# A change to a kernel

A Trainium2 kernel in raw Bass. Each change is traced through the code before it is run; then its result is given, and at the end why.

## The inputs

From the reference program:

~~~python
kernel_name = 'mk_decoder_preln_d1_seqx_r4_3ccc3a'
~~~

The reference program's inputs, by name, type and shape:

~~~text
x: float32 [16, 128, 1024]
ctx_4096: float32 [16, 128, 1024]
L0_attn_w_q_down: float32 [1024, 384]
L0_attn_w_q_up_nope: float32 [384, 4096]
L0_attn_w_q_up_rope: float32 [384, 2048]
L0_attn_w_kv_down: float32 [1024, 128]
L0_attn_w_k_rope: float32 [1024, 64]
L0_attn_w_uk: float32 [4096, 128]
L0_attn_w_uv: float32 [4096, 128]
L0_attn_w_out: float32 [4096, 1024]
L0_ffn_k0: bool [1024, 1024]
L0_ffn_s0: float32 []
L0_ffn_k1: bool [1024, 1024]
L0_ffn_s1: float32 []
L0_ffn_k2: bool [1024, 1024]
L0_ffn_s2: float32 []
~~~

## The kernel

This version passes the check below. Parts that the changes do not touch are left out, as marked.

~~~python
from contextlib import ExitStack
import numpy as np
import concourse.bass as bass
from concourse import mybir
F32 = mybir.dt.float32
F32R = mybir.dt.float32r
U8 = mybir.dt.uint8
I32 = mybir.dt.int32
ACT = mybir.ActivationFunctionType
ALU = mybir.AluOpType
AX_X = mybir.AxisListType.X
P = 128
BATCHES, SEQ, D = 16, 128, 1024
TOKENS = BATCHES * SEQ
KT = D // P
HEADS, QL, KVL, DN, DR, DV = 32, 384, 128, 128, 64, 128
QT = QL // P
# ... lines 18 to 20 left out
PAIR = 2
CH = 512
CHUNKS = TOKENS // CH
BPC = CH // SEQ
GROUPS = 2
CPG = CHUNKS // GROUPS
BPG = BATCHES // GROUPS
EPS = 1e-5
SCORE_SCALE = float(1.0 / np.sqrt(np.float32(DN + DR)))
# ... lines 30 to 38 stand in the diff
def three_passes(pe, out, w_hi, w_lo, x_hi, x_lo, first, last):
    pe.matmul(out, w_hi, x_hi, start=first, stop=False)
    pe.matmul(out, w_hi, x_lo, start=False, stop=False)
    return pe.matmul(out, w_lo, x_hi, start=False, stop=last)
def decoder(nc, a, scratch, out_d):
    x, w_down, w_heads, w_rope, context, signs, consts = (
        a["x"], a["w_down"], a["w_heads"], a["w_rope"], a["context"], a["signs"], a)
    tok_d, wabs_d, wvo_d, wqr_d, parts_d, x1_d, x2_d = scratch
    STEPS, UNITS, ROPES = 8, 4, CPG
    LAYERS, HID = 3, 2 * KT
    COLUMNS, LAST_COLUMNS = ((0, CH), (CH, D)), ((0, CH), (CH, CH + CH // 2), (CH + CH // 2, D))
    PARTS = 2 * PAIR
# ... lines 51 to 86 left out
    WQR_W, WABS_W, WVO_W = QT * 2 * P, PAIR * QL, PAIR * D
    USES_PREPARED, USES_OPENING, USES_FULL, USES_SWITCH, USES_LATER = 8, 10, 24, 14, 12
    ctx = ExitStack()
    with ctx:
        TABLES, HOME, ALL = 0, 2688, 212832
        first_byte = 16512
        ctx.enter_context(nc.sbuf_tensor("arena", [P, ALL], U8))
        def at(offset, name, shape, dt=F32):
            return nc.alloc_sbuf_tensor_at(name, shape, dt, offset=first_byte + offset)
        def home(offset, name, shape, dt=F32):
            return at(HOME + offset, name, shape, dt)
        ident, mask, cos, sin = (at(TABLES + 512 * i, name, [P, SEQ]) for i, name in enumerate(
            ("at_ident", "at_mask", "at_cos", "at_sin")))
        row_stats = at(TABLES + 2560, "at_row_stats", [P, 3, 2, PARTS])
        nmax, sums, rsum = ([row_stats[:, j, i] for i in range(2)] for j in range(3))
# ... lines 102 to 114 stand in the diff
        pT_hi = home(161792, "at_pT_hi", [P, CH], F32R)
        pT_lo = home(163840, "at_pT_lo", [P, CH], F32R)
        val_hi = [home(165888 + 2048 * i, f"at_val_hi{i}", [P, CH], F32R) for i in range(2)]
        val_lo = [home(169984 + 2048 * i, f"at_val_lo{i}", [P, CH], F32R) for i in range(2)]
        qrope1 = home(174080, "at_qrope1", [P, QUAD, CH], F32R)
        wvo1 = home(182272, "at_wvo1", [P, 2, WVO_W], F32R)
        ring = [home(200928 + 4 * ITEM_B * i, f"ab_raw{i}", [P, ITEM_B]) for i in range(2)]
# ... lines 122 to 124 left out
        wvo, qlat, qrope = [wvo0, wvo1], [qlat0, qlat1], [qrope0, qrope1]
# ... lines 126 to 140 left out
        kv_raw = home(198656, "pj_kv_raw", [P, CH])
# ... lines 142 to 172 left out
        def bank(name):
            return ctx.enter_context(nc.psum_tensor(name, [P, CH], F32))
        def sem(name):
            return ctx.enter_context(nc.semaphore(name))
        qbank = [bank(f"at_qbank{i}") for i in range(2)]
        score = ctx.enter_context(nc.psum_tensor("at_score", [P, PARTS, 2, SEQ], F32))
        turned, value = bank("at_turned"), bank("at_value")
        outb = [bank(f"at_out{i}") for i in range(2)]
        down = [score[:, 2 * i:2 * i + 2].rearrange("p a b s -> p (a b s)") for i in range(2)] + [
            turned[:], value[:], outb[0][:]]
        prep_turned = outb[1]
        cr_turned, cr_out = qbank, [turned, value]
        cr_score, cr_pT = score[:, 0, 0], score[:, 2, 0]
        cr_out_last = down[0]
        ff_turned, ff_lin, ff_out = outb, qbank, [turned, value]
# ... lines 188 to 197 left out
        tok_hi, tok_lo = sem("pj_tok_hi"), sem("pj_tok_lo")
        kr_hi, kr_lo = sem("pj_kr_hi"), sem("pj_kr_lo")
        k_sin_done, rot_ready = sem("pj_k_sin_done"), sem("pj_rot_ready")
        cq_out = [sem(f"pj_cq_out{c}") for c in range(CPG)]
        key_out = [sem(f"pj_key_out{c}") for c in range(CPG)]
        ring_in = [sem(f"ab_ring_in{i}") for i in range(2)]
        ab_mm, ab_hi = sem("ab_mm"), sem("ab_hi")
        wabs_out, wvo_out, wabs_in, wvo_in = ([sem(f"at_{n}{p}") for p in range(2)] for n in (
            "wabs_out", "wvo_out", "wabs_in", "wvo_in"))
        wqr_raw_in, wqr_hi, wqr_lo, wqr_out, wqr_in = (sem(f"at_wqr_{n}") for n in ("raw_in", "hi", "lo", "out", "in"))
# ... lines 208 to 214 stand in the diff
        max_ready, exp_ready = sem("at_max_ready"), sem("at_exp_ready")
        rsum_ready, probs_ready = sem("at_rsum_ready"), sem("at_probs_ready")
        turn_ready, pT_hi_done, pT_lo_done = sem("at_turn_ready"), sem("at_pT_hi_done"), sem("at_pT_lo_done")
        value_ready, val_hi_done, val_lo_done = (sem(f"at_{n}") for n in ("value_ready", "val_hi_done", "val_lo_done"))
        out_ready, added = sem("at_out_ready"), sem("at_added")
        cr_x_in, cr_key_in, cr_value_in = ([sem(f"cr_{n}{i}") for i in range(4)] for n in ("x_in", "key_in", "value_in"))
        cr_mv_done, cr_var_done, cr_rstd_done, cr_shift_done = (sem(f"cr_{n}") for n in (
# ... lines 222 to 242 left out
        def place(s):
            return s // 2 % 2, s // UNITS % CPG
# ... lines 245 to 265 left out
        def out_of(i, m):
            return kv_raw if m == 3 else (outs if i < N - 1 else outs_last)[min(m, 3)]
# ... lines 268 to 271 left out
        x1_chunks = x1_d.rearrange("(c b p) d -> c p b d", c=CPG, p=P)
# ... lines 273 to 316 left out
        def _(sp):
            def load_pair(q, pair, i):
                sp.dma_start(ring[i][:, 0:2 * ITEM_A].rearrange("p (h n) -> p h n", h=2),
                             w_heads[q][:, 2 * pair:2 * pair + 2, 0:ITEM_A]).then_inc(ring_in[i], 16)
# ... lines 321 to 327 left out
            def relayout_out(m, c):
                sp.wait_ge(rope_lo, 2 * (ROPES * m + c + 1))
                sp.dma_start(parts_d[c], as_f32(rope_parts[:])).then_inc(parts_out[c], 16)
            def relayout_in(m, c):
                sp.wait_ge(parts_out[c], 16 * (m + 1))
                of = parts_d[c].rearrange("(h p) j n -> j p h n", h=QUAD)
                for j in range(4):
# ... lines 335 to 340 stand in the diff
                sp.dma_start(x1_chunks[c], acc[:, BPC * c:BPC * (c + 1), :]).then_inc(x1_out[c], 16)
            def store_wabs(q, p, uses):
                sp.wait_ge(q_taken, uses)
                sp.dma_start(wabs_d[q][:, p], as_f32(wabs[p][:]).rearrange("p a n -> p (a n)")).then_inc(wabs_out[p], 16)
            def store_wvo(q, p, uses):
                sp.wait_ge(q_taken, uses)
                sp.dma_start(wvo_d[q][:, p], as_f32(wvo[p][:]).rearrange("p a n -> p (a n)")).then_inc(wvo_out[p], 16)
            def store_wqr(q):
                sp.wait_ge(wqr_lo, q + 1)
                sp.dma_start(wqr_d[q], as_f32(wqr[:]).rearrange("p a n -> p (a n)")).then_inc(wqr_out, 16)
            def load_wabs(q, p):
                sp.dma_start(as_f32(wabs[p][:]).rearrange("p a n -> p (a n)"), wabs_d[q][:, p]).then_inc(wabs_in[p], 16)
            def load_wvo(q, p):
                sp.dma_start(as_f32(wvo[p][:]).rearrange("p a n -> p (a n)"), wvo_d[q][:, p]).then_inc(wvo_in[p], 16)
            def load_wqr(q):
                sp.dma_start(as_f32(wqr[:]).rearrange("p a n -> p (a n)"), wqr_d[q]).then_inc(wqr_in, 16)
# ... lines 357 to 371 left out
            def preparation():
# ... lines 373 to 390 left out
                load_w_turned(1)
                load_turned(1, 1)
                for to, name in ((mask, "mask"), (cos, "cos"), (sin, "sin")):
                    sp.dma_start(to[:], consts[name]).then_inc(const_in, 16)
                for p in range(2):
                    sp.sem_inc(wabs_out[p], 16)
                    sp.sem_inc(wvo_out[p], 16)
# ... lines 398 to 410 stand in the diff
                load_pair(0, 1, 1)
                load_turned(1, 2)
                load_x_tile(1, 2)
                load_x_tile(1, 3)
                load_turned(1, 3)
                load_turned(2, 0)
# ... lines 417 to 428 left out
                sp.wait_ge(ab_mm, 4)
                load_head(0, 1, 1)
                store_wabs(0, 1, 4)
                load_turned(3, 0)
                store_queries(1)
                load_turned(3, 1)
                load_turned(3, 2)
                store_keys(1)
                sp.wait_ge(cq_out[1], 16)
                sp.wait_ge(key_out[1], 16)
                for t in range(BPC):
                    load_x_tile(3, t)
                load_raw_rope(0)
                sp.wait_ge(ab_mm, 6)
                load_head(0, 2, 0)
                load_turned(3, 3)
                sp.wait_ge(ab_mm, 8)
                load_head(0, 3, 1)
                store_wvo(0, 0, 8)
# ... lines 448 to 477 left out
                relayout_out(q + 1, 1)
                store_wvo(q + 1, 0, uses + USE["full"][6] + 3)
            def switch_quad(m):
                relayout_in(m, 1)
                sp.wait_ge(wqr_out, 16 * (QUADS + 1))
                sp.wait_ge(rope_mm, 2 * ROPES * (m + 1))
                load_wqr(0)
                for c in range(CPG):
# ... lines 486 to 504 stand in the diff
                store_x1(0, 0)
# ... lines 506 to 512 stand in the diff
                load_wvo(0, 0)
                sp.wait_ge(value_ready, STEPS * m + 8)
                load_tokens(1, KV_HI, KR_HI, kv_in)
                relayout(m + 1, 1)
                sp.wait_ge(wvo_out[1], 16 * (QUADS + 1))
                sp.wait_ge(out_ready, 4 * (STEPS * m + 8))
# ... lines 519 to 521 left out
            def later_quad(m, q1, first=False):
# ... lines 523 to 527 left out
                sp.wait_ge(ql_mm, PAIR * (UNITS * m + 3))
                load_wabs(q1, 0)
                sp.wait_ge(ql_mm, PAIR * (UNITS * m + 4))
# ... lines 531 to 558 left out
            sp.wait_ge(ql_mm, PAIR * (UNITS * LAST + 2))
# ... lines 560 to 610 left out
            for t in range(BPC):
                for n, (lo, hi) in enumerate(COLUMNS if t < BPC - 1 else LAST_COLUMNS):
                    cols = slice(lo, hi)
                    sp.wait_ge(ff_summed, 2 * (BPC * c + t) + n + 1)
                    sp.dma_start(out_chunks[c][:, t, cols], ff_x[c % 2][:, t, cols]).then_inc(y_out[c % 2], 16)
# ... lines 616 to 618 left out
        def _(pe):
# ... lines 620 to 636 left out
            def turn_kv(i):
                pe.wait_ge(scaled, 5 * i + 4)
                pe.wait_ge(prep_turn_hi, hi_at["r", i] + 1)
                for b in range(BPC):
                    ins = pe.transpose(prep_turned[:, b * P:(b + 1) * P], kv_raw[:, b * P:(b + 1) * P], ident[:])
                ins.then_inc(prep_turn_ready, 1)
            def project(i, m, k):
# ... lines 644 to 651 left out
                if m == 0 and s < 2:
                    cols = slice(0, P)
                    pe.wait_ge(prep_turn_hi, hi_at["x", s] + 1)
                    pe.matmul(down[0], w_hi[:, k, cols], x_hi, start=k == 0, stop=False)
                    pe.matmul(down[0], w_lo[:, k, cols], x_hi, start=False, stop=False)
                    pe.wait_ge(prep_turn_taken, lo_at["x", s] + 1)
                    ins = pe.matmul(down[0], w_hi[:, k, cols], x_lo, start=False, stop=False)
                elif m < 4:
                    cols = slice(m * P, (m + 1) * P)
                    ins = three_passes(pe, down[m], w_hi[:, k, cols], w_lo[:, k, cols], x_hi, x_lo,
# ... lines 662 to 672 left out
            def absorb_pair(i, use, taken):
                for h in range(2):
                    if not (isinstance(taken, int) and taken + h <= 0):
                        pe.wait_ge(q_taken, taken + h)
                    at = h * ITEM_A
                    for k in range(QT):
                        ins = pe.matmul(qbank[(use + h) % 2][:, k * P:(k + 1) * P],
# ... lines 680 to 682 left out
            def absorb_head(i, use, taken):
                for n in range(2):
                    pe.wait_ge(q_taken, taken + n)
                    pe.matmul(qbank[(use + n) % 2][:], ring[i][:, 0:DV], ring[i][:, DV + n * CH:DV + (n + 1) * CH],
                              start=True, stop=True).then_inc(ab_mm, 1)
            def absorb_half(m, s, n, i, use, taken):
                pe.wait_ge(w_lo_done, cuts(m, s, n))
                pe.wait_ge(q_taken, taken)
                low = ring_low[i]
                three_passes(pe, qbank[use % 2][:], uv_hi[:], low[:, 0:DV], proj_hi[:],
                             low[:, DV + n * CH:DV + (n + 1) * CH], True, True).then_inc(ab_mm, 1)
            def latent(u, h, use, taken):
                pair, c = place(2 * u)
                pe.wait_ge(q_taken, taken)
                for k in range(QT):
                    cols = slice(h * QL + k * P, h * QL + (k + 1) * P)
                    ins = three_passes(pe, qbank[use % 2][:], wabs[pair][:, 0, cols], wabs[pair][:, 1, cols],
                                       tok[:, c, CQ_HI + k * CH:CQ_HI + (k + 1) * CH],
                                       tok[:, c, CQ_LO + k * CH:CQ_LO + (k + 1) * CH], k == 0, k == QT - 1)
                ins.then_inc(ql_mm, 1)
            def rope_half(c, half, use, taken):
                pe.wait_ge(q_taken, taken)
                for k in range(QT):
                    cols = slice((2 * k + half) * P, (2 * k + half + 1) * P)
                    ins = three_passes(pe, qbank[use % 2][:], wqr[:, 0, cols], wqr[:, 1, cols],
                                       tok[:, c, CQ_HI + k * CH:CQ_HI + (k + 1) * CH],
                                       tok[:, c, CQ_LO + k * CH:CQ_LO + (k + 1) * CH], k == 0, k == QT - 1)
# ... lines 710 to 713 left out
            def scores(m, s, group, taken):
                pair, c = place(s)
                u = s // 2
                if not (isinstance(m, int) and STEPS * m + s == 0):
                    pe.wait_ge(score_taken, STEPS * m + s)
                pe.wait_ge(q_taken, taken)
                if s % UNITS == 0:
                    if group:
                        pe.wait_ge(key_in[c], 2 * 16)
                    pe.wait_ge(qrope_in[c], 64 * (m + s // STEPS + 1))
# ... lines 724 to 740 stand in the diff
                for j in range(PARTS):
                    ins = pe.transpose(turned[:, j * SEQ:(j + 1) * SEQ], probs[s % 2][:, j, :], ident[:])
                ins.then_inc(turn_ready, 1)
            def values(m, s, group):
                _, c = place(s)
                if group:
                    pe.wait_ge(kv_in[c], 16)
                elif s == UNITS:
                    pe.wait_ge(prep_turn_taken, lo_at["kv", N - 1] + 1)
                pe.wait_ge(pT_lo_done, STEPS * m + s + 1)
                for bl in range(2):
                    cols = batch_cols(s, bl)
                    at = slice(bl * PAIR * SEQ, (bl + 1) * PAIR * SEQ)
                    ins = three_passes(pe, value[:, at], tok[:, c, KV_HI + cols.start:KV_HI + cols.stop],
                                       tok[:, c, KV_LO + cols.start:KV_LO + cols.stop],
                                       pT_hi[:, at], pT_lo[:, at], True, True)
                ins.then_inc(value_ready, 1)
            def output(m, s, bl):
                pair, _ = place(s)
                for n in range(2):
                    pe.wait_ge(added, 4 * (STEPS * m + s) + 2 * bl + n + 1)
                    for h in range(PAIR):
                        at = slice((bl * PAIR + h) * SEQ, (bl * PAIR + h + 1) * SEQ)
                        cols = slice(h * D + n * CH, h * D + (n + 1) * CH)
                        ins = three_passes(pe, outb[n][:], val_hi[s % 2][:, at], val_lo[s % 2][:, at],
                                           wvo[pair][:, 0, cols], wvo[pair][:, 1, cols],
                                           h == 0, h == PAIR - 1)
                    ins.then_inc(out_ready, 1)
            def preparation():
                pe.wait_ge(eps_set, 1)
                for n in (CH, CH, CH // 2):
                    pe.matmul(qbank[1][:, 0:n], kv_raw[:, 0:P], kv_raw[:, 0:n], start=True, stop=True)
                first = USES_PREPARED
                for i in range(N):
                    for k in range(KT if i < N - 1 else KT - 2):
# ... lines 776 to 783 left out
                        if beside := BESIDE.get((i, k)):
# ... lines 785 to 791 left out
                            elif what == "rope":
                                pe.wait_ge(wqr_lo, 1)
                                pe.wait_ge(tok_lo, 4 * (N - 2) + QT)
# ... lines 795 to 800 left out
            def opening():
                first = USES_PREPARED
                pe.wait_ge(down_taken, taken(N - 1, 1))
                pe.wait_ge(tok_lo, 4 * (N - 1))
# ... lines 805 to 811 left out
                pe.wait_ge(tok_lo, 4 * (N - 1) + QT)
# ... lines 813 to 818 left out
            def slot(m, s, end, kind, first):
# ... lines 820 to 825 left out
                pair, _ = place(s)
                if kind in ("full", "switch"):
                    pe.wait_ge(q_taken, first + (use[0] + 3 if pair else -3))
                elif s in (0, 2):
                    pe.wait_ge(wvo_in[pair], 16 * (m - QUADS + 1))
                output(m, s, 0)
                u = s // 2 + 2
                if u < end // 2:
                    taken = use[s] - 1
                    if kind in ("switch", "later") and u >= UNITS and s % 2 == 0:
                        pe.wait_ge(wabs_in[place(2 * u)[0]], 16 * (m - QUADS + 2))
                        if kind == "switch":
                            pe.wait_ge(cq_in[place(2 * u)[1]], 16)
# ... lines 839 to 843 left out
                part = absorbed(kind, s)
                if part and part[0] == "B":
                    absorb_half(m, s, 0, (AHEAD + part[3]) % 2, use[s] + 1, first + use[s])
                output(m, s, 1)
                if s in ROPE_AT and end > STEPS:
                    if kind == "full":
                        pe.wait_ge(wqr_lo, m + 2)
                    else:
                        pe.wait_ge(wqr_in, 16 * (m - QUADS + 2))
                        if kind == "switch":
                            pe.wait_ge(cq_in[ROPE_AT[s]], 16)
                    rope(ROPE_AT[s], use[s] + 1, first + use[s])
                if part:
                    what, _, _, at = part
# ... lines 858 to 863 left out
            def cross_turn(b):
                pe.wait_ge(cr_hn_ready, b + 1)
                if b == 0:
                    pe.wait_ge(q_taken, first_use_later(LAST) + len(USE["last"]))
# ... lines 868 to 994 left out
        def _(act):
            def cut_w_down(j):
                rows = PIECES[j]
                act.wait_ge(w_in[j], 16)
                act.activation(w_hi[:, rows, 0:WC], w_raw[:, rows, :], ACT.Copy).then_inc(w_hi_done, 1)
# ... lines 1000 to 1002 left out
            def take_spread(of, i):
# ... lines 1004 to 1006 left out
                act.activation((means if of == "m" else rdevs)[:], prep_turned[:], ACT.Copy).then_inc(prep_turn_hi, 1)
            def cut_x(s):
# ... lines 1009 to 1019 left out
                act.activation(hT_hi[:, s % SLICES, :], xt[:, s % KT, :], ACT.Copy).then_inc(prep_turn_hi, 1)
            def sum_weights(m):
                act.wait_ge(wt_in[m // 3], 16)
                act.activation(w_turned[:, m, :], w_turned[:, m, :], ACT.Copy, scale=-1.0,
                               accum_out=w_sum[:, m:m + 1]).then_inc(w_sum_done, 1)
            def query(i, m):
                act.wait_ge(scaled, 5 * i + m + 1)
                act.activation(tok[:, i % CPG, CQ_HI + m * CH:CQ_HI + (m + 1) * CH], out_of(i, m)[:],
                               ACT.Copy).then_inc(tok_hi, 1)
            def keys(i):
# ... lines 1030 to 1036 stand in the diff
                    act.wait_ge(cq_out[i % CPG], 16)
                for m in range(QT):
                    query(i, m)
            def rope_keys(i):
                act.wait_ge(rot_ready, i + 1)
                act.activation(tok[0:DR, i % CPG, KR_HI:KR_HI + CH], rot_of(i)[:], ACT.Copy)
                act.activation(tok[DR:P, i % CPG, KR_HI:KR_HI + CH], rot_of(i)[:], ACT.Copy).then_inc(kr_hi, 1)
            def kv_values(i):
                act.wait_ge(prep_turn_ready, turn_at["kv", i] + 1)
                act.activation(tok[:, i % CPG, KV_HI:KV_HI + CH], prep_turned[:], ACT.Copy).then_inc(prep_turn_hi, 1)
            def take_pair(p, use, part):
                for h in range(2):
                    act.wait_ge(ab_mm, part + h + 1)
                    act.activation(wabs[p][:, 0, h * QL:(h + 1) * QL], qbank[(use + h) % 2][:, 0:QL],
                                   ACT.Copy).then_inc(ab_hi, 1)
            def take_head(h, use, part):
                for n in range(2):
                    at = h % 2 * D + n * CH
                    act.wait_ge(ab_mm, part + n + 1)
                    act.activation(wvo[h // 2][:, 0, at:at + CH], qbank[(use + n) % 2][:], ACT.Copy).then_inc(ab_hi, 1)
            def cut_half(n, i, part):
                act.wait_ge(ab_mm, part + n)
                if n == 0:
                    act.activation(uv_hi[:], ring[i][:, 0:DV], ACT.Copy)
# ... lines 1061 to 1067 stand in the diff
                    act.wait_ge(parts_out[1 - c], moved)
                for half in range(2):
                    act.wait_ge(rope_sum, 2 * at + half + 1)
                    act.activation(rope_parts[:, half, :], rope_tmp[:, 2 * half, :], ACT.Copy).then_inc(rope_hi, 1)
            def exps(m, s):
                i = s % 2
                act.wait_ge(max_ready, STEPS * m + s + 1)
# ... lines 1075 to 1078 left out
            def turn(m, s):
                act.wait_ge(turn_ready, STEPS * m + s + 1)
                act.activation(pT_hi[:], turned[:], ACT.Copy).then_inc(pT_hi_done, 1)
            def values(m, s):
                act.wait_ge(value_ready, STEPS * m + s + 1)
                act.activation(val_hi[s % 2][:], value[:], ACT.Copy).then_inc(val_hi_done, 1)
            def preparation():
# ... lines 1086 to 1093 left out
                for i in range(N):
                    for k in range(KT):
# ... lines 1096 to 1108 left out
                        if k == 3 and i:
                            rope_keys(i - 1)
                        if k == 2 and i:
                            keys(i - 1)
                            kv_values(i - 1)
                        if (i, k) == (N - 1, 0):
                            act.wait_ge(wqr_raw_in, 16)
                            act.activation(wqr[:, 0], wqr_raw, ACT.Copy).then_inc(wqr_hi, 1)
# ... lines 1117 to 1139 left out
            def opening():
                first = USES_PREPARED
                keys(N - 1)
# ... lines 1143 to 1151 left out
            def slot(m, s, end, kind, first):
# ... lines 1153 to 1155 left out
                part = absorbed(kind, s)
                if part:
                    what, h, ahead, at = part
                    i, count = (AHEAD + at) % 2, 2 * (AHEAD + ITEMS * m + at)
                if part and what == "B":
                    act.wait_ge(ring_in[i], 16 * (ITEMS // 2 * m + (AHEAD + at) // 2 + 1))
                    if opens(m, s):
                        act.wait_ge(tok_lo, 4 * N)
# ... lines 1164 to 1170 left out
                if opens(m, s, 1):
                    rope_keys(N - 1)
                if part and what == "B":
# ... lines 1174 to 1177 left out
                if part:
# ... lines 1179 to 1187 left out
                if s == 0 and kind == "full":
                    act.wait_ge(wqr_raw_in, 16 * (m + 2))
                    act.wait_ge(wqr_out, 16 * (m + 2))
                    act.activation(wqr[:, 0], wqr_raw, ACT.Copy).then_inc(wqr_hi, 1)
# ... lines 1192 to 1197 left out
            def cross_turn(b):
                if b >= 2:
                    act.wait_ge(cr_score_ready, b - 1)
                for half in range(2):
                    act.wait_ge(cr_turn_ready, 2 * b + half + 1)
                    act.activation(cr_qT[b % 2][:, half * 4:half * 4 + 4, :],
                                   cr_turned[half][:].rearrange("p (k s) -> p k s", k=4),
                                   ACT.Copy).then_inc(cr_turn_taken, 1)
# ... lines 1206 to 1209 left out
            def cross_probs(b):
# ... lines 1211 to 1213 left out
                act.activation(cr_weights[b % 2][:], cr_pT, ACT.Copy).then_inc(cr_pT_taken, 1)
            def feed_turn(c, t, half):
                act.wait_ge(ff_turn_ready, 2 * BPC * c + 2 * t + half + 1)
                act.activation(act_hi[c % 2][half][:, :, t * P:(t + 1) * P],
                               ff_turned[half][:].rearrange("p (k s) -> p k s", k=4), ACT.Copy).then_inc(ff_turn_hi, 1)
# ... lines 1219 to 1244 left out
            def feed_hidden(c, layer):
                to = (c + layer + 1) % 2
                for m in range(KT):
# ... lines 1248 to 1254 left out
                    act.activation(act_hi[to][m // 4][:, m % 4, :], hid[:, m % 2, :], ACT.Copy).then_inc(hid_hi, 1)
# ... lines 1256 to 1278 left out
        def _(pool):
            def cut_w_down(j):
                rows = PIECES[j]
                pool.wait_ge(w_hi_done, j + 1)
                pool.tensor_tensor(w_lo[:, rows, :], w_raw[:, rows, 0:4 * P], as_f32(w_hi[:, rows, 0:4 * P]),
                                   ALU.subtract).then_inc(w_lo_done, 1)
                pool.tensor_tensor(w_hi[:, rows, WC:5 * P], w_raw[:, rows, 4 * P:WC], as_f32(w_hi[:, rows, 4 * P:WC]),
                                   ALU.subtract).then_inc(w_lo_done, 1)
            def scale_outputs(i, which):
                pool.wait_ge(prep_turn_hi, hi_at["r", i] + 1)
                for m in which:
# ... lines 1290 to 1292 left out
                    pool.tensor_tensor(of, of, rdevs[0:rows], ALU.mult).then_inc(scaled, 1)
            def query(i, m):
                c = i % CPG
                pool.wait_ge(tok_hi, 4 * i + m + 1)
                pool.tensor_tensor(tok[:, c, CQ_LO + m * CH:CQ_LO + (m + 1) * CH], out_of(i, m)[:],
                                   as_f32(tok[:, c, CQ_HI + m * CH:CQ_HI + (m + 1) * CH]),
                                   ALU.subtract).then_inc(tok_lo, 1)
# ... lines 1300 to 1302 left out
            def rope_keys_low(i):
                c = i % CPG
                pool.wait_ge(kr_hi, i + 1)
                pool.tensor_tensor(tok[0:DR, c, KR_LO:KR_LO + CH], rot_of(i)[:],
                                   as_f32(tok[0:DR, c, KR_HI:KR_HI + CH]), ALU.subtract).then_inc(kr_lo, 1)
            def cut_half(m, s, n, i):
                pool.wait_ge(w_hi_done, cuts_high(m, s, n))
                low = ring_low[i]
                if n == 0:
                    pool.tensor_tensor(low[:, 0:DV], ring[i][:, 0:DV], as_f32(uv_hi[:]), ALU.subtract)
                cols = slice(DV + n * CH, DV + (n + 1) * CH)
                pool.tensor_tensor(low[:, cols], ring[i][:, cols], as_f32(proj_hi[:]), ALU.subtract).then_inc(w_lo_done, 1)
            def cut_rope(m):
                pool.wait_ge(wqr_hi, m + 1)
                pool.tensor_tensor(wqr[:, 1], wqr_raw, as_f32(wqr[:, 0]), ALU.subtract).then_inc(wqr_lo, 1)
            def normalise(m, s):
                i = s % 2
                pool.wait_ge(rsum_ready, STEPS * m + s + 1)
                pool.tensor_tensor(probs[i][:], probs[i][:], rsum[i].unsqueeze(2).to_broadcast([P, PARTS, SEQ]),
                                   ALU.mult).then_inc(probs_ready, 1)
            def rope_sums(taken):
                pool.wait_ge(q_taken, taken)
                for half, op in ((0, ALU.subtract), (1, ALU.add)):
                    pool.tensor_tensor(rope_tmp[:, 2 * half, :], rope_tmp[:, 2 * half, :],
                                       rope_tmp[:, 2 * half + 1, :], op).then_inc(rope_sum, 1)
            def rope_low(m, c):
                at = ROPES * m + c
                for half in range(2):
                    pool.wait_ge(rope_hi, 2 * at + half + 1)
                    pool.tensor_tensor(rope_parts[:, 2 + half, :], rope_tmp[:, 2 * half, :],
                                       as_f32(rope_parts[:, half, :]), ALU.subtract).then_inc(rope_lo, 1)
            def opening():
# ... lines 1335 to 1338 left out
                for i in range(N - 1):
                    scale_outputs(i, range(QT) if i == N - 2 else range(4))
                    for m in range(QT):
# ... lines 1342 to 1355 left out
            def slot(m, s, end, kind, first):
                finish = s - 1 in ROPE_AT and end > STEPS
                part = absorbed(kind, s)
                heads = part is not None and part[0] == "B"
                if heads:
                    cut_half(m, s, 0, (AHEAD + part[3]) % 2)
                if finish:
                    rope_sums(first + USE[kind][s - 1] + 3)
                if heads:
                    cut_half(m, s, 1, (AHEAD + part[3]) % 2)
# ... lines 1366 to 1374 left out
            for c in range(CPG):
                ins = pool.memset(as_f32(tok[DR:P, c, KR_LO:KR_LO + CH]), 0.0)
            ins.then_inc(zeroed, 1)
            pool.wait_ge(zeroed, 1)
            def cross_root(b):
# ... lines 1380 to 1383 left out
                pool.tensor_scalar(cr_shift[:, b:b + 1], cr_mv[:, b, 0:1], cr_rstd[:, b:b + 1], -1.0,
                                   ALU.mult, ALU.mult).then_inc(cr_shift_done, 1)
# ... lines 1386 to 1388 left out
            def plain_signs(k):
                return pool.tensor_scalar(ff_w[0][:, k, :], ff_bits[0][:, k, :], 2.0, -1.0, ALU.mult, ALU.add)
            def cross():
                pool.wait_ge(bits_in[0], 16)
                pool.wait_ge(ql_mm, PAIR * (UNITS * LAST + UNITS))
# ... lines 1394 to 1406 left out
            def feed():
                pool.wait_ge(ff_const_in, 16 * 3)
                pool.wait_ge(cr_summed, 2 * BATCHES)
                for l in (1, 2):
# ... lines 1411 to 1413 left out
                    for k in range(KT // 2, KT):
                        ins = pool.tensor_scalar(ff_w[l][:, k, :], ff_bits[l][:, k, :], sign_mul[:, k:k + 1],
                                                 sign_add[:, k:k + 1], ALU.mult, ALU.add)
# ... lines 1417 to 1429 left out
        def _(dve):
# ... lines 1431 to 1445 left out
            def cut_first_weights():
                dve.wait_ge(w_hi_done, 1)
                rows = PIECES[0]
                dve.tensor_tensor(w_lo[:, rows, :], w_raw[:, rows, 0:4 * P], as_f32(w_hi[:, rows, 0:4 * P]),
                                  ALU.subtract).then_inc(w_lo_done, 1)
            def cut_first_rope_weights():
                rows = PIECES[0]
                dve.tensor_tensor(w_hi[:, rows, WC:5 * P], w_raw[:, rows, 4 * P:WC], as_f32(w_hi[:, rows, 4 * P:WC]),
                                  ALU.subtract).then_inc(w_lo_done, 1)
            def cut_x(s):
                dve.wait_ge(prep_turn_hi, hi_at["x", s] + 1)
                dve.tensor_tensor(hT_lo[:, s % SLICES, :], xt[:, s % KT, :], as_f32(hT_hi[:, s % SLICES, :]),
                                  ALU.subtract).then_inc(prep_turn_taken, 1)
            def centre_outputs(i, which):
# ... lines 1460 to 1462 left out
                for m in which:
# ... lines 1464 to 1468 left out
                    dve.scalar_tensor_tensor(out=of, in0=means[0:rows], scalar=w_sum[0:rows, m:m + 1],
                                             in1=down[m][0:rows], op0=ALU.mult, op1=ALU.add).then_inc(down_taken, 1)
# ... lines 1471 to 1473 left out
                    if i == N - 1 and m == 2:
                        query(i, 0)
            def query(i, m):
                c = i % CPG
                dve.wait_ge(tok_hi, 4 * i + m + 1)
                dve.tensor_tensor(tok[:, c, CQ_LO + m * CH:CQ_LO + (m + 1) * CH], out_of(i, m)[:],
# ... lines 1480 to 1491 stand in the diff
                    return rows.rearrange("p (b s) -> p b s", b=BPC)
                def table(of, rows, n):
                    return of[rows, :].unsqueeze(1).to_broadcast([n, BPC, SEQ])
                x1, x2 = slice(0, HALF), slice(HALF, DR)
                if 0 in which:
                    dve.wait_ge(scaled, 5 * i + 5)
                    if 0 < i < N - 1:
                        dve.wait_ge(kr_lo, i)
                    dve.tensor_tensor(by_batches(rot_of(i)[:]), by_batches(of[0:DR, :]), table(cos, slice(0, DR), DR),
                                      ALU.mult)
                if 1 in which:
                    dve.scalar_tensor_tensor(out=by_batches(sin_of(i)[x1, :]), in0=by_batches(of[x2, :]), scalar=-1.0,
                                             in1=table(sin, x2, HALF), op0=ALU.mult, op1=ALU.mult)
                if 2 in which:
                    dve.tensor_tensor(by_batches(sin_of(i)[x2, :]), by_batches(of[x1, :]), table(sin, x1, HALF),
                                      ALU.mult).then_inc(k_sin_done, 1)
            def kv_values(i):
                c = i % CPG
                dve.wait_ge(prep_turn_hi, hi_at["kv", i] + 1)
                dve.tensor_tensor(tok[:, c, KV_LO:KV_LO + CH], prep_turned[:],
                                  as_f32(tok[:, c, KV_HI:KV_HI + CH]), ALU.subtract).then_inc(prep_turn_taken, 1)
            def take_pair(p, use, part):
                for h in range(2):
                    cols = slice(h * QL, (h + 1) * QL)
                    dve.wait_ge(ab_hi, part + h + 1)
                    dve.tensor_tensor(wabs[p][:, 1, cols], qbank[(use + h) % 2][:, 0:QL], as_f32(wabs[p][:, 0, cols]),
                                      ALU.subtract).then_inc(q_taken, 1)
            def take_head(h, use, part):
                for n in range(2):
                    cols = slice(h % 2 * D + n * CH, h % 2 * D + (n + 1) * CH)
                    dve.wait_ge(ab_hi, part + n + 1)
# ... lines 1523 to 1531 stand in the diff
                                             qbank[use % 2][:].rearrange("p (b s) -> p b s", b=BPC),
                                             table[:].unsqueeze(1).to_broadcast([P, BPC, SEQ]), ALU.mult)
                dve.wait_ge(rope_mm, 2 * (ROPES * m + c) + half + 1)
                times(half, (cos, sin)[half])
                times(2 + half, (sin, cos)[half]).then_inc(q_taken, 1)
            def rope(m, c, use, used):
# ... lines 1538 to 1541 left out
            def first_rope(taken):
                dve.wait_ge(q_taken, taken)
                for half, op in ((0, ALU.subtract), (1, ALU.add)):
                    dve.tensor_tensor(rope_tmp[:, 2 * half, :], rope_tmp[:, 2 * half, :],
                                      rope_tmp[:, 2 * half + 1, :], op).then_inc(rope_sum, 1)
                for half in range(2):
                    dve.wait_ge(rope_hi, half + 1)
                    dve.tensor_tensor(rope_parts[:, 2 + half, :], rope_tmp[:, 2 * half, :],
                                      as_f32(rope_parts[:, half, :]), ALU.subtract).then_inc(rope_lo, 1)
            def largest(m, s):
                i, count = s % 2, STEPS * m + s + 1
                dve.wait_ge(score_ready, count)
                dve.tensor_tensor(probs[i][:], score[:, :, 1], mask[:].unsqueeze(1).to_broadcast([P, PARTS, SEQ]),
                                  ALU.add).then_inc(crossed, 1)
                dve.wait_ge(crossed, count)
                dve.tensor_tensor(probs[i][:], score[:, :, 0], probs[i][:], ALU.add).then_inc(score_taken, 1)
# ... lines 1558 to 1563 left out
            def turn(m, s):
                dve.wait_ge(pT_hi_done, STEPS * m + s + 1)
                dve.tensor_tensor(pT_lo[:], turned[:], as_f32(pT_hi[:]), ALU.subtract).then_inc(pT_lo_done, 1)
            def values(m, s):
                dve.wait_ge(val_hi_done, STEPS * m + s + 1)
                dve.tensor_tensor(val_lo[s % 2][:], value[:], as_f32(val_hi[s % 2][:]),
                                  ALU.subtract).then_inc(val_lo_done, 1)
            def add(m, s, bl, n, g):
                _, c = place(s)
                if bl == 0 and n == 0:
                    dve.wait_ge(acc_in[c], 16 * (g + 1))
                at = acc[:, BPC * c + 2 * (s % 2) + bl, n * CH:(n + 1) * CH]
                dve.wait_ge(out_ready, 4 * (STEPS * m + s) + 2 * bl + n + 1)
                dve.tensor_tensor(at, outb[n][:], at, ALU.add).then_inc(added, 1)
# ... lines 1578 to 1583 stand in the diff
                cut_x(1)
                first = USES_PREPARED
                for i in range(N):
                    for k in range(KT):
                        s = KT * i + k
                        if k == KT - 1 and i < N - 1:
                            centre_outputs(i, (0,) if i else range(5))
# ... lines 1591 to 1602 left out
                        if k == 2 and i:
                            if i == 1:
                                dve.wait_ge(const_in, 16 * 3)
                            keys(i - 1)
                            rope_keys(i - 1)
# ... lines 1608 to 1621 left out
            def opening():
# ... lines 1623 to 1639 left out
                dve.sem_inc(added, 2)
                take_head(2, first + 8, 8)
                keys(N - 1)
            def slot(m, s, end, kind, first):
# ... lines 1644 to 1650 left out
                if opens(m, s):
                    rope_keys(N - 1, (0,))
                if opens(m, s, 1):
                    rope_keys(N - 1, (2,))
# ... lines 1655 to 1666 left out
                if opens(m, s):
                    rope_keys(N - 1, (1,))
# ... lines 1669 to 1672 left out
                if part := absorbed(kind, s):
                    what, h, _, at = part
# ... lines 1675 to 1701 left out
            def cross_add(b):
                dve.wait_ge(cr_rtotal_ready, b + 1)
                for n in range(2):
                    cols = slice(n * CH, (n + 1) * CH)
# ... lines 1706 to 1710 left out
                    dve.scalar_tensor_tensor(out=x2_of(b)[:, cols], in0=of, scalar=cr_rtotal[:, b:b + 1],
                                             in1=x1_of(b)[:, cols], op0=ALU.mult, op1=ALU.add).then_inc(cr_summed, 1)
# ... lines 1713 to 1728 left out
            def feed_normalise(c, t):
# ... lines 1730 to 1735 left out
                dve.tensor_scalar(normed(c, t), ff_x[c % 2][:, t, :], ff_mv[:, t, 0:1], ff_rstd[:, t:t + 1],
                                  ALU.subtract, ALU.mult).then_inc(ff_hn_ready, 1)
            def feed_turn(c, t, half):
                cols = slice(t * P, (t + 1) * P)
                dve.wait_ge(ff_turn_hi, 2 * BPC * c + 2 * t + half + 1)
                dve.tensor_tensor(act_lo[c % 2][half][:, :, cols], ff_turned[half][:].rearrange("p (k s) -> p k s", k=4),
                                  as_f32(act_hi[c % 2][half][:, :, cols]), ALU.subtract).then_inc(ff_turn_lo, 1)
            def cross():
                for b in range(BATCHES):
# ... lines 1745 to 1758 left out
                    if b == 1:
                        dve.wait_ge(ff_const_in, 16 * 3)
                        dve.tensor_scalar(scale2[:, 0:LAYERS], scale[:, 0:LAYERS], 2.0, None, ALU.mult).then_inc(scale2_ready, 1)
# ... lines 1762 to 1767 left out
            def feed_hidden(c, layer):
                to = (c + layer + 1) % 2
                for m in range(KT):
                    dve.wait_ge(hid_hi, HID * c + KT * layer + m + 1)
                    dve.tensor_tensor(act_lo[to][m // 4][:, m % 4, :], hid[:, m % 2, :],
                                      as_f32(act_hi[to][m // 4][:, m % 4, :]), ALU.subtract).then_inc(hid_lo, 1)
# ... lines 1774 to 1777 left out
            def feed():
                for c in range(CHUNKS):
# ... lines 1780 to 1783 left out
                    for t in range(BPC):
                        last = (c, t) == (CHUNKS - 1, BPC - 1)
                        for n, (lo, hi) in enumerate(LAST_COLUMNS if last else COLUMNS):
                            at = ff_x[c % 2][:, t, lo:hi]
                            dve.wait_ge(ff_out_ready, 2 * BPC * c + 2 * t + n + 1)
                            dve.scalar_tensor_tensor(out=at, in0=ff_out[n % 2][:, 0:hi - lo], scalar=scale[:, 2:3],
                                                     in1=at, op0=ALU.mult, op1=ALU.add).then_inc(ff_summed, 1)
# ... lines 1791 to 1803 left out
def build(nc, a, out):
    def scratch(name, shape):
        return nc.dram_tensor(name, shape, F32, kind="Internal").ap()
    decoder(nc, a, (scratch("tok_d", [CPG, P, PACK]), scratch("wabs_d", [QUADS, P, 2, 2 * PAIR * QL]),
                    scratch("wvo_d", [QUADS, P, 2, 2 * PAIR * D]), scratch("wqr_d", [QUADS, P, 2 * QT * 2 * P]),
                    scratch("parts_d", [CPG, P, 4, CH]), scratch("x1_d", [TOKENS // GROUPS, D]),
                    scratch("x2_d", [TOKENS, D])), out)
def constants():
# ... lines 1812 to 1818 left out
    root = np.float32(np.sqrt(SCORE_SCALE))
# ... lines 1820 to 1829 left out
def kernel(x, ctx_4096, L0_attn_w_q_down, L0_attn_w_q_up_nope, L0_attn_w_q_up_rope, L0_attn_w_kv_down,
# ... lines 1831 to 1844 left out
    w_rope = np.asarray(L0_attn_w_q_up_rope).reshape(QT, P, QUADS, QUAD, 2, HALF).transpose(2, 1, 0, 4, 3, 5)
    w_rope = w_rope.reshape(QUADS, P, QT, 2, P)
# ... lines 1847 to 1862 left out
~~~

## The check

Each version is built for the chip and then run in the instruction-level simulator with its race detector on. The run must end, and the outputs must be finite and agree with the reference within bounds. A version can fail by a data race, a semaphore race, a deadlock, NaN or inf, wrong values, a read of memory that it has not written, or a refusal by the build. The simulator fills memory that was never written with NaN and refuses most reads of bytes that still belong to an earlier tile.

## Change 1, to the kernel above

~~~diff
--- before.py
+++ after.py
@@ -30,9 +30,9 @@
 MASKED = -1e30
 HEAD_W = QL + KVL + KVL + D
 CQ_HI, CQ_LO = 0, QT * CH
-KT_HI, KT_LO = 2 * QT * CH, 2 * QT * CH + CH
-KV_HI, KV_LO = KT_LO + CH, KT_LO + 2 * CH
-KR_HI, KR_LO = KT_LO + 3 * CH, KT_LO + 4 * CH
+KEYS, UNUSED = 2 * QT * CH, 2 * QT * CH + CH
+KV_HI, KV_LO = UNUSED + CH, UNUSED + 2 * CH
+KR_HI, KR_LO = UNUSED + 3 * CH, UNUSED + 4 * CH
 PACK = KR_LO + CH
 def as_f32(ap):
     return ap.bitcast(F32)
@@ -102,13 +102,14 @@
         limits = at(TABLES + 2656, "at_limits", [P, 8])
         eps, power = limits[:, 0:1], limits[:, 4:8]
         tok = home(0, "at_tok", [P, CPG, PACK], F32R)
+        compressed = [home(4 * (PACK * c + KEYS), f"at_keys{c}", [P, CH]) for c in range(CPG)]
         wabs = [home(49152 + 6144 * i, f"at_wabs{i}", [P, 2, WABS_W], F32R) for i in range(2)]
         wqr = home(61440, "at_wqr", [P, 2, WQR_W], F32R)
         qrope0 = home(67584, "at_qrope0", [P, QUAD, CH], F32R)
         rope_parts = home(75776, "at_rope_parts", [P, 4, CH], F32R)
-        qlat1 = home(83968, "at_qlat1", [P, 2, PAIR, CH], F32R)
+        qlat1 = home(83968, "at_qlat1", [P, PAIR, CH])
         rope_tmp = home(92160, "at_rope_tmp", [P, 4, CH])
-        qlat0 = home(100352, "at_qlat0", [P, 2, PAIR, CH], F32R)
+        qlat0 = home(100352, "at_qlat0", [P, PAIR, CH])
         wvo0 = home(108544, "at_wvo0", [P, 2, WVO_W], F32R)
         acc = home(124928, "at_acc", [P, BPG, D])
         probs = [home(157696 + 2048 * i, f"at_probs{i}", [P, PARTS, SEQ]) for i in range(2)]
@@ -208,7 +209,7 @@
         q_taken = sem("at_q_taken")
         cq_in, key_in, kv_in, acc_in, x1_out, qrope_in, parts_out = ([sem(f"at_{n}{c}") for c in range(CPG)] for n in (
             "cq_in", "key_in", "kv_in", "acc_in", "x1_out", "qrope_in", "parts_out"))
-        ql_mm, ql_hi = sem("at_ql_mm"), sem("at_ql_hi")
+        ql_mm, ql_out = sem("at_ql_mm"), sem("at_ql_out")
         rope_mm, rope_sum = sem("at_rope_mm"), sem("at_rope_sum")
         rope_hi, rope_lo = sem("at_rope_hi"), sem("at_rope_lo")
         score_ready, crossed, score_taken = sem("at_score_ready"), sem("at_crossed"), sem("at_score_taken")
@@ -335,6 +336,8 @@
                     sp.dma_start(as_f32(qrope[c][j * HALF:(j + 1) * HALF]), of[j]).then_inc(qrope_in[c], 16)
             def load_tokens(c, lo, hi, done):
                 sp.dma_start(as_f32(tok[:, c, lo:hi]), tok_d[c][:, lo:hi]).then_inc(done[c], 16)
+            def load_compressed(c):
+                sp.dma_start(compressed[c][:], tok_d[c][:, KEYS:UNUSED]).then_inc(key_in[c], 16)
             def load_x(g, c):
                 sp.dma_start(acc[:, BPC * c:BPC * (c + 1), :], x_chunks[CPG * g + c]).then_inc(acc_in[c], 16)
             def store_x1(g, c):
@@ -398,13 +401,13 @@
                 sp.sem_inc(wqr_out, 16)
                 def store_queries(i):
                     sp.wait_ge(tok_lo, 4 * i + QT)
-                    sp.dma_start(tok_d[i][:, 0:KT_HI], as_f32(tok[:, i, 0:KT_HI])).then_inc(cq_out[i], 16)
+                    sp.dma_start(tok_d[i][:, 0:KEYS], as_f32(tok[:, i, 0:KEYS])).then_inc(cq_out[i], 16)
                 def store_keys(i):
                     sp.wait_ge(zeroed, 1)
                     sp.wait_ge(kr_lo, i + 1)
                     sp.wait_ge(tok_lo, 4 * i + 4)
                     sp.wait_ge(prep_turn_taken, lo_at["kv", i] + 1)
-                    sp.dma_start(tok_d[i][:, KT_HI:PACK], as_f32(tok[:, i, KT_HI:PACK])).then_inc(key_out[i], 16)
+                    sp.dma_start(tok_d[i][:, KEYS:PACK], as_f32(tok[:, i, KEYS:PACK])).then_inc(key_out[i], 16)
                 load_x_tile(1, 0)
                 load_pair(0, 0, 0)
                 load_x_tile(1, 1)
@@ -486,19 +489,19 @@
                     sp.wait_ge(cq_out[c], 16)
                     sp.wait_ge(key_out[c], 16)
                 sp.wait_ge(ql_mm, PAIR * (UNITS * m + 2))
-                load_tokens(0, CQ_HI, KT_HI, cq_in)
+                load_tokens(0, CQ_HI, KEYS, cq_in)
                 store_wvo(m, 1, first_use(m) + USE["switch"][0] + 3)
                 sp.wait_ge(wabs_out[0], 16 * (QUADS + 1))
                 sp.wait_ge(ql_mm, PAIR * (UNITS * m + 3))
                 load_wabs(0, 0)
                 sp.wait_ge(score_ready, STEPS * m + 4)
-                load_tokens(0, KT_HI, KV_HI, key_in)
+                load_compressed(0)
                 load_tokens(0, KR_HI, PACK, key_in)
                 sp.wait_ge(value_ready, STEPS * m + 4)
                 load_tokens(0, KV_HI, KR_HI, kv_in)
                 sp.wait_ge(wabs_out[1], 16 * (QUADS + 1))
                 sp.wait_ge(ql_mm, PAIR * (UNITS * m + 4))
-                load_tokens(1, CQ_HI, KT_HI, cq_in)
+                load_tokens(1, CQ_HI, KEYS, cq_in)
                 load_wabs(0, 1)
                 relayout(m + 1, 0)
                 sp.wait_ge(added, 4 * (STEPS * m + 4) + 2)
@@ -506,7 +509,7 @@
                 sp.wait_ge(x1_out[0], 16)
                 load_x(1, 0)
                 sp.wait_ge(score_ready, STEPS * m + 8)
-                load_tokens(1, KT_HI, KV_HI, key_in)
+                load_compressed(1)
                 load_tokens(1, KR_HI, PACK, key_in)
                 sp.wait_ge(wvo_out[0], 16 * (QUADS + 1))
                 sp.wait_ge(out_ready, 4 * (STEPS * m + 6))
@@ -724,17 +727,15 @@
                 if s == UNITS and not group:
                     pe.wait_ge(kr_lo, N)
                     pe.wait_ge(tok_lo, 4 * N)
-                keys = tok[:, c, KT_HI:KT_HI + 2 * CH].rearrange("p (part t) -> p part t", part=2)
+                keys = compressed[c]
                 rope_keys = tok[:, c, KR_HI:KR_HI + 2 * CH].rearrange("p (part t) -> p part t", part=2)
                 for bl in range(2):
                     cols = batch_cols(s, bl)
                     for h in range(PAIR):
                         j = bl * PAIR + h
-                        q_hi, q_lo = (qlat[u % 2][:, i, h, cols] for i in range(2))
-                        pe.matmul(score[:, j], q_hi, keys[:, :, cols], start=True, stop=False)
-                        pe.matmul(score[:, j, 0], q_lo, keys[:, 0, cols], start=False, stop=False)
-                        ins = pe.matmul(score[:, j], qrope[c][:, pair * PAIR + h, cols], rope_keys[:, :, cols],
-                                        start=False, stop=True)
+                        pe.matmul(score[:, j], qrope[c][:, pair * PAIR + h, cols], rope_keys[:, :, cols],
+                                  start=True, stop=False)
+                        ins = pe.matmul(score[:, j, 0], qlat[u % 2][:, h, cols], keys[:, cols], start=False, stop=True)
                 ins.then_inc(score_ready, 1)
             def turn(m, s):
                 pe.wait_ge(probs_ready, STEPS * m + s + 1)
@@ -1030,7 +1031,7 @@
                 act.wait_ge(scaled, 5 * i + 4)
                 if i >= CPG:
                     act.wait_ge(key_out[i % CPG], 16)
-                act.activation(tok[:, i % CPG, KT_HI:KT_HI + CH], kv_raw[:], ACT.Copy,
+                act.activation(compressed[i % CPG][:], kv_raw[:], ACT.Copy,
                                scale=SCORE_SCALE).then_inc(tok_hi, 1)
             def chunk_queries(i):
                 if i >= CPG:
@@ -1061,7 +1062,7 @@
                 act.activation(proj_hi[:], ring[i][:, DV + n * CH:DV + (n + 1) * CH], ACT.Copy).then_inc(w_hi_done, 1)
             def latent(m, u, h, use):
                 act.wait_ge(ql_mm, PAIR * (UNITS * m + u) + h + 1)
-                act.activation(qlat[u % 2][:, 0, h, :], qbank[use % 2][:], ACT.Copy).then_inc(ql_hi, 1)
+                act.activation(qlat[u % 2][:, h, :], qbank[use % 2][:], ACT.Copy).then_inc(ql_out, 1)
             def rope(m, c, moved):
                 at = ROPES * m + c
                 if moved is not None:
@@ -1480,12 +1481,9 @@
                                   as_f32(tok[:, c, CQ_HI + m * CH:CQ_HI + (m + 1) * CH]),
                                   ALU.subtract).then_inc(tok_lo, 1)
             def keys(i):
-                c = i % CPG
                 dve.wait_ge(tok_lo, 4 * i + QT)
                 dve.wait_ge(tok_hi, 4 * i + 4)
-                dve.scalar_tensor_tensor(out=tok[:, c, KT_LO:KT_LO + CH], in0=kv_raw[:], scalar=SCORE_SCALE,
-                                         in1=as_f32(tok[:, c, KT_HI:KT_HI + CH]), op0=ALU.mult,
-                                         op1=ALU.subtract).then_inc(tok_lo, 1)
+                dve.sem_inc(tok_lo, 1)
             def rope_keys(i, which=range(3)):
                 of = out_of(i, 4)
                 def by_batches(rows):
@@ -1523,9 +1521,8 @@
                     dve.tensor_tensor(wvo[h // 2][:, 1, cols], qbank[(use + n) % 2][:], as_f32(wvo[h // 2][:, 0, cols]),
                                       ALU.subtract).then_inc(q_taken, 1)
             def latent(m, u, h, use):
-                dve.wait_ge(ql_hi, PAIR * (UNITS * m + u) + h + 1)
-                dve.tensor_tensor(qlat[u % 2][:, 1, h, :], qbank[use % 2][:], as_f32(qlat[u % 2][:, 0, h, :]),
-                                  ALU.subtract).then_inc(q_taken, 1)
+                dve.wait_ge(ql_out, PAIR * (UNITS * m + u) + h + 1)
+                dve.sem_inc(q_taken, 1)
             def rope_half(m, c, half, use):
                 def times(out, table):
                     return dve.tensor_tensor(rope_tmp[:, out, :].rearrange("p (b s) -> p b s", b=BPC),
@@ -1578,6 +1575,7 @@
             def preparation():
                 dve.memset(kv_raw[:], 0.0).then_inc(eps_set, 1)
                 dve.memset(eps[:], EPS).then_inc(eps_set, 1)
+                dve.memset(as_f32(tok[:, 0, UNUSED:UNUSED + CH]), 0.0)
                 cut_first_weights()
                 cut_x(0)
                 cut_first_rope_weights()
~~~

### Trace

1. Hunks in diff order.
   - Constants: `KT_HI, KT_LO` become `KEYS, UNUSED`; no offset moves.
   - Buffers: `compressed[c]` is an F32 tensor of its own, placed by `home` on bytes inside `tok`; `qlat0/1` become F32 `[P, PAIR, CH]`.
   - Semaphore: `ql_hi` becomes `ql_out`.
   - SP: `load_compressed`, `store_queries`, `store_keys` and the switch loads use the new names.
   - PE `scores`: rope first with start, then one fp32 matmul into part 0.
   - ACT: `keys` writes `compressed`; `latent` writes the single-plane `qlat`.
   - DVE: `keys` and `latent` become waits plus `sem_inc`; one memset of `tok[:, 0, UNUSED:...]` is added.

2. Addresses. `KEYS = 2*3*512 = 3072`, `UNUSED = 3584`, `KV_HI = 4096`, `KV_LO = 4608`, `KR_HI = 5120`, `KR_LO = 5632`, `PACK = 6144`. The old `KV_HI = KT_LO + CH` gave the same 4096. `compressed[0]` starts at byte 12288 and `compressed[1]` at 4*(6144+3072) = 36864, each 2048 bytes long. These are exactly the old high plane for c = 0 and 1. `qlat1` takes 83968 to 88064 and `qlat0` 100352 to 104448, both inside their former 8192 bytes, so no neighbour is reached.

3. Operand legality in `scores`. `qlat[u % 2][:, h, cols]` is F32 `[P, 128]`, and so is `keys[:, cols]`. Plain fp32 pairs already run in `absorb_head` from `ring`. The rope pair stays F32R with F32R. Each matmul has one dtype on both sides, and both write fp32 PSUM. The precision dropped from the low planes is carried by the full fp32 operands.

4. Does the new accumulation order lose a partial sum? `score` is 4*2*128*4 = 4096 bytes: j = 0, 1 in the first bank and j = 2, 3 in the second. For j = 0, rope with `start=True` clears the bank's bits and writes both parts; the latent product then adds to part 0, whose bits are set. j = 1 starts next and clears the bits of j = 0 as well, but the Trainium skill's PSUM page says that only bits are cleared and data stays, and j = 0 gets no further matmul. The last trip, j = 3, behaves the same in the second bank.

5. Part 1 now holds only q_rope times `KR_LO`, and part 0 holds rope-high plus latent. `largest` adds `score[:, :, 1]`, the mask and `score[:, :, 0]`, so the sum is complete. Part 1 never gets `stop=True`. The skill's PSUM page says that last_mm has no observable effect on hardware, and nothing printed makes this a failure.

6. Key production. ACT writes `compressed[i % CPG]` with `scale=SCORE_SCALE` and raises `tok_hi` to 4i+4. DVE waits `tok_lo >= 4i+3` and `tok_hi >= 4i+4`, then increments `tok_lo` to 4i+4. For i = 0: waits 3 and 4, reaches 4. For i = 2: waits 11 and 12, reaches 12. For i = 3: waits 15 and 16, reaches 16 = `4 * N`. PE's waits on 4*(N-1) and 4*N therefore still follow the ACT write.

7. Can the next `centre_outputs` overwrite `kv_raw` while ACT still reads it? DVE itself passes `tok_hi >= 4i+4` before reaching its writes for the next chunk. Could Pool's `query(i+1, 0)` supply the increment to 4i+4 first? It needs `scaled` for chunk i+1, which depends on `centre_outputs` issued at k = 7 after `keys(i)` at k = 2. That closes both.

8. Key reload. `load_compressed(c)` and the `KR_HI:PACK` load each add 16, giving the 32 of `pe.wait_ge(key_in[c], 2 * 16)`. Both follow `score_ready` at 4 or 8 steps, when the old keys have been read. DRAM columns 3072 to 3584 were stored by `store_keys`. The UNUSED columns are neither reloaded nor read by the PE.

9. `store_keys` still copies `KEYS:PACK`, UNUSED included. For c = 0 the new DVE memset writes bytes 14336 to 16384, and `store_keys(0)` waits for `prep_turn_taken` from a much later DVE op on the FIFO engine. For c = 1 the bytes are 38912 to 40960 and no memset names them. Who writes them? The preparation buffers `w_raw`, `xt`, `w_turned` and others have their places in lines 126 to 172, left out. `w_raw` at `KT*576*4 = 18432` bytes could lie over tok's second half, but this cannot be confirmed. Likewise for whether the c = 0 memset hits an aliased buffer. The printed lines show no failure here, though this remains a real risk.

10. `latent` on DVE. ACT fills `qlat` and raises `ql_out`; DVE waits for the count PAIR*(4m+u)+h+1, then raises `q_taken`. Only ACT reads the bank now, and its read is complete at that increment, so reuse of `qbank` and the reads of `qlat` in `scores` are ordered. The count per use stays one.

11. Can the bare `sem_inc` overtake an earlier DVE op's `q_taken`? The skill's PSUM page warns that a sequencer increment does not wait for in-flight engine work. PE's latent waits only for its bank's earlier use (`taken = use[s] - 1`), so the previous use is not covered by that wait. In `slot` there is one latent per step, and `largest` makes DVE wait for its own `crossed`, raised by a later engine op on a FIFO queue; a drain of this sort between two slots covers the previous slot's `take_head` and rope ops. The exact order in slot and opening is in left-out lines (1623 to 1639, 1644 to 1666), so the overtaking is possible but not shown.

12. WAR on `qlat`: ACT writes after `ql_mm`, which the PE raises after the scores it issued earlier, and the skill's TensorE page says that matmuls complete in program order. The narrowed write lands only in plane h.

13. Weighing. Arithmetic, offsets, counts and PSUM order agree. The riskiest access is the `store_keys(1)` read of the unused columns, with the bare `q_taken` increment next; neither is shown to fail. For the central new access, fp32 keys read by the PE, `dve.wait_ge(tok_hi, 4 * i + 4)` before the increment is the closing line. The forecast is a pass with moderate confidence.

Verdict before the run: it passes the check (chance of passing: 64 in 100).

### Result

The version read memory that it had not written, or went out of bounds.

~~~text
RuntimeError: Attempt to read data for sbuf tensor at_tok_55 (id: 13) accessed memory that's potentially conflicting with
  - at_keys0_56 (line 95, 
~~~

## Trying a fix

The message says that a read through `at_tok` met bytes belonging to `at_keys0`; what follows its line number is cut. `at_keys0` spans bytes 12288 to 14336 of each partition, columns 3072 to 3584 of chunk 0. ACT `keys` writes them through `compressed[0]`, then `store_keys(0)` reads `as_f32(tok[:, i, KEYS:PACK])`, one source over both. The change's separate allocation set this off. Chunk 1 has the same slip. A repair must make writer, store, reload and matmul name one tensor; an fp32 view of `tok` does so without a second DMA or new `key_out` counts. The same store also copies UNUSED: for chunk 1 nothing printed writes it, and for chunk 0 the early memset likely meets preparation buffers. Filling it in DVE `keys`, where the old low plane was written, mends both.

~~~diff
--- before.py
+++ after.py
@@ -103,5 +103,5 @@
         eps, power = limits[:, 0:1], limits[:, 4:8]
         tok = home(0, "at_tok", [P, CPG, PACK], F32R)
-        compressed = [home(4 * (PACK * c + KEYS), f"at_keys{c}", [P, CH]) for c in range(CPG)]
+        compressed = [as_f32(tok[:, c, KEYS:UNUSED]) for c in range(CPG)]
         wabs = [home(49152 + 6144 * i, f"at_wabs{i}", [P, 2, WABS_W], F32R) for i in range(2)]
         wqr = home(61440, "at_wqr", [P, 2, WQR_W], F32R)
@@ -1484,5 +1484,5 @@
                 dve.wait_ge(tok_lo, 4 * i + QT)
                 dve.wait_ge(tok_hi, 4 * i + 4)
-                dve.sem_inc(tok_lo, 1)
+                dve.memset(as_f32(tok[:, i % CPG, UNUSED:KV_HI]), 0.0).then_inc(tok_lo, 1)
             def rope_keys(i, which=range(3)):
                 of = out_of(i, 4)
@@ -1576,5 +1576,4 @@
                 dve.memset(kv_raw[:], 0.0).then_inc(eps_set, 1)
                 dve.memset(eps[:], EPS).then_inc(eps_set, 1)
-                dve.memset(as_f32(tok[:, 0, UNUSED:UNUSED + CH]), 0.0)
                 cut_first_weights()
                 cut_x(0)
~~~

All accesses to the keys now go through `at_tok`, and both UNUSED blocks are written after the waits that guarded the old low plane and before the `tok_lo` count that `store_keys` awaits. Counts and space stay the same. The new risks are indexing a view with `[:]` and an fp32 matmul operand taken from an F32R tensor. The bare `q_taken` increment in `latent` could still hide a second fault, so a pass is likely but not certain. Chance of passing: 73 in 100.

The patched version was refused by the build.

~~~text
DOES NOT COMPILE: [INTERNAL_ERROR] [NCC_INLA001] Unhandled exception with message: === BIR verification failed ===
Reason: Instruction output is consumed by FP32r matmult I-1308 but is not rounded to FP32r
Instruction: I-7059
Opcode: Activation
Instruction Source: (Activation: I-7059)Source Kernel "kernel:"File "kernel.py",line 1034
Output index: 0
Argument AP:
Access Pattern: [[12288,128],[1,512]]
Offset: 3072
Memory Location: {at_tok_55}@SB<0,19200>(128x49152)#Internal DebugInfo: <at_tok_55||[128, 2, 6144]>
[cut]
~~~

### A second try, on top of the first

The run shows that the first patch fell short: the build refused it before simulation. Instruction I-7059, the Activation at kernel.py line 1034, writes offset 3072 (chunk 0, column KEYS) of `at_tok_55`, and the message calls that location consumed by FP32r matmult I-1308 without rounding. This is ACT `keys` writing plain fp32 through the view, while the rope matmuls read `tok` as F32R. The separate allocation was needed, so the store must be mended: columns 3072 to 3584 go through `compressed[i]`, 4096 to 6144 through `tok`, and UNUSED is skipped. Waiters expect `key_out` at 16, and no spare semaphore can be allocated. The first DMA therefore raises `cq_out[i]` from 16 to 32, issued after SP has seen 16, and SP awaits 32 before the second DMA.

~~~diff
--- before.py
+++ after.py
@@ -103,5 +103,5 @@
         eps, power = limits[:, 0:1], limits[:, 4:8]
         tok = home(0, "at_tok", [P, CPG, PACK], F32R)
-        compressed = [as_f32(tok[:, c, KEYS:UNUSED]) for c in range(CPG)]
+        compressed = [home(4 * (PACK * c + KEYS), f"at_keys{c}", [P, CH]) for c in range(CPG)]
         wabs = [home(49152 + 6144 * i, f"at_wabs{i}", [P, 2, WABS_W], F32R) for i in range(2)]
         wqr = home(61440, "at_wqr", [P, 2, WQR_W], F32R)
@@ -408,5 +408,8 @@
                     sp.wait_ge(tok_lo, 4 * i + 4)
                     sp.wait_ge(prep_turn_taken, lo_at["kv", i] + 1)
-                    sp.dma_start(tok_d[i][:, KEYS:PACK], as_f32(tok[:, i, KEYS:PACK])).then_inc(key_out[i], 16)
+                    sp.wait_ge(cq_out[i], 16)
+                    sp.dma_start(tok_d[i][:, KEYS:UNUSED], compressed[i][:]).then_inc(cq_out[i], 16)
+                    sp.wait_ge(cq_out[i], 32)
+                    sp.dma_start(tok_d[i][:, KV_HI:PACK], as_f32(tok[:, i, KV_HI:PACK])).then_inc(key_out[i], 16)
                 load_x_tile(1, 0)
                 load_pair(0, 0, 0)
@@ -1484,5 +1487,5 @@
                 dve.wait_ge(tok_lo, 4 * i + QT)
                 dve.wait_ge(tok_hi, 4 * i + 4)
-                dve.memset(as_f32(tok[:, i % CPG, UNUSED:KV_HI]), 0.0).then_inc(tok_lo, 1)
+                dve.sem_inc(tok_lo, 1)
             def rope_keys(i, which=range(3)):
                 of = out_of(i, 4)
~~~

The keys are written and read only under `at_keys0` and `at_keys1`, whose allocation passed the build before, and UNUSED is never copied. Waits for `cq_out` at 16 stay sound, because the extra increment follows the counted one, and `key_out` at 16 implies both stores. The risks are a `store_queries(0)` that a left-out line might place after `store_keys(0)`, and hidden faults such as the bare `q_taken` increment. A pass is more likely than not. Chance of passing: 66 in 100.

The patched version passed the check.

The pass confirms that splitting the store by tensor name satisfies the check; it was not run on a chip. The patch only quiets the check: the same key bytes are copied. It splits one store into two, the second issued after the first has landed, and stops copying the unused columns. The early memset is gone too; no run tested its removal alone, and its clash with preparation buffers was a guess. No printed message shows "no spare semaphore can be allocated".

## Why change 1 failed

The deciding rule is the stated check, which refuses a read of bytes that still belong to an earlier tile; here it applies to two overlapping handles. Before the change both key planes were written and stored through `tok`, so one name owned them. For the key bytes, the order around the store was already sound.

The first patch broke a second rule, the build's: an Activation's output that, as the message puts it, is consumed by an FP32r matmult must be rounded to FP32r. The build applied it to the fp32 key write although the F32R matmuls read other columns of `tok`. The separate F32 tensor keeps the keys clear of it.

By the code's addresses a chip would read the key bytes just written; the unused columns were copied out but never reloaded. Only the checker objects (not run on a chip).

The trace in hindsight. Step 9 went wrong. It quoted the right access, "`store_keys` still copies `KEYS:PACK`", but asked only about the UNUSED columns and closed with "The printed lines show no failure here". Step 2 had computed where `compressed[0]` lies, and step 6 that ACT writes it. No step asked under which name the store reads it back. Setting `act.activation(compressed[i % CPG][:]` beside `as_f32(tok[:, i, KEYS:PACK])` showed the mismatch before the run.

Step 9's suspicion about the unwritten UNUSED columns of chunk 1 concerned the same DMA line; the patched version no longer reads them, and no run tested that suspicion alone. Its width of 576 for `w_raw` follows from the printed cut of `w_raw[:, rows, 4 * P:WC]` into `w_hi[:, rows, WC:5 * P]`, whose equal widths make `WC` 576; where `w_raw` lies is left out. Step 13 carried the miss of step 9 into its weighing: it named the unused columns as the riskiest access and left out the key columns of the same store. The bare `sem_inc(q_taken, 1)` doubted in step 11 stands in the patched version too, so it did not fail this check; the chip is not run.

To carry over. When a change gives part of a buffer a second tensor name at the same bytes, list every remaining access through the old name, wide DMA stores included, and check that each read uses the name that last wrote those bytes. Before merging the names instead, check that the old tensor's dtype rules allow the new write.
